# A change to a kernel

A Trainium2 kernel in raw Bass. Each change is traced through the code before it is run; then its result is given, and at the end why.

## The inputs

From the reference program:

~~~python
kernel_name = 'mk_gnn_resnorm_d2_gnn_r64_ab9b79'
~~~

The reference program's inputs, by name, type and shape:

~~~text
x: float32 [100000, 64]
src: int32 [50000]
dst: int32 [50000]
edge_attr_64: float32 [50000, 64]
edge_weight: float32 [50000]
edge_weight_n2: float32 [50000]
L0_gnn_W1: float32 [128, 128]
L0_gnn_b1: float32 [128]
L0_gnn_W2: float32 [128, 64]
L0_gnn_b2: float32 [64]
L1_gnn_Wq: float32 [4, 16, 16]
L1_gnn_Wk: float32 [4, 16, 16]
L1_gnn_Wv: float32 [4, 16, 16]
~~~

## The kernel

This version passes the check below.

~~~python
from contextlib import ExitStack
import concourse.bass as bass
from concourse import mybir
F32 = mybir.dt.float32
BF16 = mybir.dt.bfloat16
I32 = mybir.dt.int32
ALU = mybir.AluOpType
ACT = mybir.ActivationFunctionType
AX_X = mybir.AxisListType.X
P = 128
G = 4
C = 10
GROUPS = [(0, 4), (4, 4), (8, 2)]
EPS = 1e-5
def build(nc, x, src, dst, edge_attr, edge_w, edge_w2, W1, b1, W2, b2, Wq, Wk, Wv, out):
    N, F = x.shape
    E = edge_attr.shape[0]
    HID = W1.shape[1]
    HEADS, FH, _ = Wq.shape
    SB = E // P // G
    T = SB * G
    TF = E // P - T
    TL = T + TF
    TAIL = E - P * TL
    assert 0 < TF < G and 0 < TAIL < P
    CHUNKS = N // P // (2 * C) * 2
    COLS = CHUNKS * C
    REST = (N - P * COLS) // C
    assert REST * C == N - P * COLS and 0 < REST <= 32 and CHUNKS % 4 == 2
    SPARE = G * P
    CF = C * F
    agg_src = nc.dram_tensor("agg_src", (N + SPARE, F), F32).ap()
    agg_dst = nc.dram_tensor("agg_dst", (N + SPARE, F), F32).ap()
    agg = [agg_src, agg_dst]
    x1 = nc.dram_tensor("x1", (N, F), F32).ap()
    acc = nc.dram_tensor("acc", (N + SPARE, F), F32).ap()
    def main_nodes(a):
        return a[0:P * COLS, :].rearrange("(p j) f -> p (j f)", p=P)
    def rest_nodes(a):
        return a[P * COLS:N, :].rearrange("(p j) f -> p (j f)", p=REST)
    def is_rest(q):
        return isinstance(q, int) and q == CHUNKS
    def rows(q):
        return REST if is_rest(q) else P
    def chunk_of(a, q):
        return rest_nodes(a) if is_rest(q) else main_nodes(a)[:, bass.ds(q * CF, CF)]
    def is_tail(k):
        return isinstance(k, int) and k == SB
    def tiles(k):
        return TF + 1 if is_tail(k) else G
    def cols(table, k):
        return table[:, T:TL + 1] if is_tail(k) else table[:, bass.ds(k * G, G)]
    ZR = 16
    ZW = (N + SPARE) * F // P // ZR
    assert ZW * P * ZR == (N + SPARE) * F and ZW >= G * F
    with ExitStack() as ctx:
        def sb(name, shape, dt=F32):
            return ctx.enter_context(nc.sbuf_tensor(name, shape, dt))
        def sem(name):
            return ctx.enter_context(nc.semaphore(name))
        def slots_of(make, name, *args, slots=2):
            return [make(f"{name}{n}", *args) for n in range(slots)]
        def for_chains(make, name, *args, slots=2):
            return [slots_of(make, f"{name}{c}_", *args, slots=slots) for c in "sd"]
        zeros = sb("zeros", [P, ZW])
        ident = sb("ident", [P, P])
        earlier = sb("earlier", [P, G * P])
        w1 = sb("w1", [2 * F, HID])
        w2 = sb("w2", [HID, F])
        b1c = sb("b1c", [HID, 1])
        b2r = sb("b2r", [P, F])
        wqkv = sb("wqkv", [F, 3 * F])
        eps = sb("eps", [P, 1])
        idx_i = [sb("src_i", [P, TL + 1], I32), sb("dst_i", [P, TL + 1], I32)]
        idx_f = [sb("src_f", [P, TL + 1]), sb("dst_f", [P, TL + 1])]
        to_spare = [sb("src_spare", [P, TL + 1]), sb("dst_spare", [P, TL + 1])]
        spare_i = sb("spare_i", [P, G], I32)
        spare_f = sb("spare_f", [P, G])
        ew = sb("ew", [P, TL + 1])
        ew2 = sb("ew2", [P, TL + 1])
        weight = sb("weight", [P, TL + 1])
        attr = slots_of(sb, "attr", [P, G * F])
        col = for_chains(sb, "col", [P, G], slots=4)
        same = for_chains(sb, "same", [P, G * G * P], BF16)
        parts = slots_of(sb, "parts", [P, 3, G * F], BF16)
        left = slots_of(sb, "left", [P, G * F])
        rank = for_chains(sb, "rank", [P, G])
        move = for_chains(sb, "move", [P, G], slots=4)
        target = for_chains(sb, "target", [P, G], I32, slots=4)
        pay = for_chains(sb, "pay", [P, G * F], slots=4)
        gidx = slots_of(sb, "gidx", [P, G], I32, slots=4)
        xg = slots_of(sb, "xg", [P, G * F], slots=4)
        xgT = slots_of(sb, "xgT", [F, G * P])
        k_sb = slots_of(sb, "k_sb", [P, G * F])
        qk = slots_of(sb, "qk", [P, G * F])
        alpha = slots_of(sb, "alpha", [P, G * HEADS])
        alpha_w = slots_of(sb, "alpha_w", [P, G * HEADS])
        msg = slots_of(sb, "msg", [P, G * F])
        x_in = slots_of(sb, "x_in", [P, CF], slots=4)
        as_in = slots_of(sb, "as_in", [P, CF], slots=4)
        ad_in = slots_of(sb, "ad_in", [P, CF], slots=4)
        xa = slots_of(sb, "xa", [P, C * 2 * F])
        xb = slots_of(sb, "xb", [P, CF], slots=4)
        xaT = slots_of(sb, "xaT", [2 * F, 4 * P])
        hT = slots_of(sb, "hT", [HID, 4 * P])
        res = slots_of(sb, "res", [P, CF])
        dev = slots_of(sb, "dev", [P, CF], slots=4)
        sq = slots_of(sb, "sq", [P, CF])
        total = slots_of(sb, "total", [P, C])
        sqsum = slots_of(sb, "sqsum", [P, C])
        std = slots_of(sb, "std", [P, C])
        rstd = slots_of(sb, "rstd", [P, C])
        y_out = slots_of(sb, "y_out", [P, CF], slots=4)
        pairs = [ctx.enter_context(nc.psum_tensor(f"pair{b}", [P, 1024], F32)) for b in range(4)]
        banks = [pairs[b // 2][:, b % 2 * 512:b % 2 * 512 + 512] for b in range(8)]
        row_ps = [[banks[0], banks[1]], [banks[2], banks[3]]]
        sum_ps = [[banks[4], banks[5]], [banks[6], banks[7]]]
        QKV = 256
        qkv_ps = [pairs[1][:, 0:G * QKV].rearrange("p (g f) -> p g f", f=QKV),
                  pairs[3][:, 0:G * QKV].rearrange("p (g f) -> p g f", f=QKV)]
        xgT_ps = [pairs[1][0:F, 0:G * P], pairs[3][0:F, 0:G * P]]
        xaT_ps = banks[0:2]
        h_ps = banks[2:4]
        y_ps = [banks[4:6], banks[6:8]]
        HALF = C // 2
        S = {name: sem(name) for name in (
            "zero_made zeroed dense_consts idx_loaded filled ident_made mask_made spare_made table_step tables_made "
            "wqkv_zero wqkv_loaded eps_made "
            "a_x_copied a_prepped a_turned a_turn_sb a_h a_h_sb a_y a_res a_sum a_dev a_sq a_sqsum a_std a_rstd a_out "
            "attr_high attr_left attr_mid attr_split msg_high msg_left msg_mid msg_split "
            "m_gidx m_turned m_turn_sb m_qkv m_k_sb m_qk m_alpha m_alpha_w m_msg "
            "f_sum f_dev f_sq f_sqsum f_std f_rstd f_out").split()}
        attr_in = slots_of(sem, "attr_in")
        a_in = slots_of(sem, "a_in", slots=4)
        a_stored = slots_of(sem, "a_stored", slots=4)
        m_got = slots_of(sem, "m_got")
        f_in = slots_of(sem, "f_in", slots=4)
        f_stored = slots_of(sem, "f_stored", slots=4)
        chain = [{n: sem(f"{n}_{c}") for n in
                  ("col", "row", "same", "moved", "target", "sum", "pay", "scatter", "landed")}
                 for c in ("s1", "d1", "s2")]
        block = ctx.enter_context(nc.Block())
        def at(i, off):
            return 4 * i + off, off % 2, 2 * i + off // 2
        def exists(step, last):
            return not isinstance(step, int) or 0 <= step <= last
        def reuse(eng, semaphore, count):
            if not isinstance(count, int) or count > 0:
                eng.wait_ge(semaphore, count)
        def v3(tile, n, inner=F):
            return tile.rearrange("p (c f) -> p c f", f=inner)
        @block.sync
        def _(sp):
            for table, a in ((idx_i[0], src), (idx_i[1], dst), (ew, edge_w), (ew2, edge_w2)):
                for n, lo, hi in ((P, 0, T), (P, T, TL), (TAIL, TL, TL + 1)):
                    sp.dma_start(table[0:n, lo:hi], a[P * lo:P * lo + n * (hi - lo)].rearrange(
                        "(p t) -> p t", p=n)).then_inc(S["idx_loaded"], 16)
            sp.wait_ge(S["zero_made"], 1)
            for a in agg:
                sp.dma_start(a.rearrange("n f -> (n f)").rearrange("(p r w) -> p r w", p=P, r=ZR),
                             zeros[:, :].unsqueeze(1).to_broadcast([P, ZR, ZW])).then_inc(S["zeroed"], 16)
            sp.dma_start(acc[N:N + SPARE, :].rearrange("(p g) f -> p (g f)", p=P),
                         zeros[:, 0:G * F]).then_inc(S["zeroed"], 16)
            sp.dma_start(w1[:, :], W1).then_inc(S["dense_consts"], 16)
            sp.dma_start(w2[:, :], W2).then_inc(S["dense_consts"], 16)
            sp.dma_start(b1c[:, :], b1.rearrange("(h o) -> h o", o=1)).then_inc(S["dense_consts"], 16)
            sp.dma_start(b2r[:, :], b2.rearrange("(o f) -> o f", o=1).to_broadcast([P, F])).then_inc(S["dense_consts"], 16)
            sp.wait_ge(S["wqkv_zero"], 1)
            for n, w in enumerate((Wq, Wk, Wv)):
                for h in range(HEADS):
                    sp.dma_start(wqkv[h * FH:(h + 1) * FH, n * F + h * FH:n * F + (h + 1) * FH],
                                 w[h]).then_inc(S["wqkv_loaded"], 16)
            attr_main = edge_attr[0:P * T, :].rearrange("(p t) f -> p (t f)", p=P)
            def load_attr(i, off):
                k, s, _ = at(i, off)
                reuse(sp, S["attr_split"], k - 1)
                if is_tail(k):
                    sp.dma_start(attr[s][:, 0:TF * F], edge_attr[P * T:P * TL, :].rearrange(
                        "(p t) f -> p (t f)", p=P)).then_inc(attr_in[s], 16)
                    sp.dma_start(attr[s][0:TAIL, TF * F:(TF + 1) * F], edge_attr[P * TL:E, :]).then_inc(attr_in[s], 16)
                else:
                    sp.dma_start(attr[s][:, :], attr_main[:, bass.ds(k * G * F, G * F)]).then_inc(attr_in[s], 16)
            for n in range(4):
                load_attr(0, n)
            with sp.Fori(1, SB // 4) as i:
                for n in range(4):
                    load_attr(i, n)
            for k in range(SB // 4 * 4, SB + 1):
                load_attr(0, k)
            sp.wait_ge(chain[0]["scatter"], 16 * (TL + 1))
            sp.wait_ge(chain[1]["scatter"], 16 * (TL + 1))
            def load_nodes(i, off):
                q, s, _ = at(i, off)
                reuse(sp, S["a_x_copied"], q - 3)
                reuse(sp, S["a_prepped"], q - 3)
                for tile, a in ((x_in, x), (as_in, agg_src), (ad_in, agg_dst)):
                    sp.dma_start(tile[off % 4][0:rows(q), :], chunk_of(a, q)).then_inc(a_in[off % 4], 16)
            for n in range(8):
                load_nodes(0, n)
            with sp.Fori(2, CHUNKS // 4) as i:
                for n in range(4):
                    load_nodes(i, n)
            for q in range(CHUNKS // 4 * 4, CHUNKS + 1):
                load_nodes(0, q)
            sp.wait_ge(chain[2]["scatter"], 16 * (TL + 1))
            def load_acc(i, off):
                q, s, _ = at(i, off)
                reuse(sp, S["f_dev"], q - 3)
                sp.dma_start(x_in[off % 4][0:rows(q), :], chunk_of(acc, q)).then_inc(f_in[off % 4], 16)
            for n in range(8):
                load_acc(0, n)
            with sp.Fori(2, CHUNKS // 4) as i:
                for n in range(4):
                    load_acc(i, n)
            for q in range(CHUNKS // 4 * 4, CHUNKS + 1):
                load_acc(0, q)
            for s in range(4):
                sp.wait_ge(f_stored[s], 16 * ((CHUNKS - s) // 4 + 1))
        @block.gpsimd
        def _(pool):
            nc.gpsimd.memset(ident[:, :], 0.0).then_inc(S["filled"], 1)
            nc.gpsimd.memset(earlier[:, :], 1.0).then_inc(S["filled"], 1)
            pool.wait_ge(S["filled"], 2)
            nc.gpsimd.affine_select(out=ident[:, :], in_=ident[:, :], compare_op=ALU.not_equal, fill=1.0, base=0,
                                    pattern=[[-1, P]], channel_multiplier=1).then_inc(S["ident_made"], 1)
            own = earlier[:, (G - 1) * P:G * P]
            nc.gpsimd.affine_select(out=own, in_=own, compare_op=ALU.is_ge, fill=0.0, base=0,
                                    pattern=[[-1, P]], channel_multiplier=1).then_inc(S["mask_made"], 1)
            nc.gpsimd.iota(spare_i[:, :], pattern=[[P, G]], base=N, channel_multiplier=1).then_inc(S["spare_made"], 1)
            def scatter(ch, dest, c, i, off):
                k, s, _ = at(i, off)
                sm = chain[ch]
                pool.wait_ge(sm["pay"], k + 1)
                if not isinstance(k, int) or k > 0:
                    pool.wait_ge(sm["scatter"], 16 * G * k)
                    pool.sem_inc(sm["landed"], 1)
                for g in range(tiles(k)):
                    nc.gpsimd.indirect_dma_start(
                        dest[:, :], bass.IndirectOffsetOnAxis(ap=target[c][off % 4][:, g:g + 1], axis=0),
                        pay[c][off % 4][:, g * F:(g + 1) * F], None, compute_op=ALU.add).then_inc(sm["scatter"], 16)
            def sums_step(i, off):
                for c in (0, 1):
                    scatter(c, agg[c], c, i, off)
            pool.wait_ge(S["zeroed"], 48)
            for n in range(4):
                sums_step(0, n)
            with pool.Fori(1, SB // 4) as i:
                for n in range(4):
                    sums_step(i, n)
            for k in range(SB // 4 * 4, SB + 1):
                sums_step(0, k)
            def prep(i, off):
                q, s, m = at(i, off)
                n = rows(q)
                pool.wait_ge(a_in[off % 4], 48 * (i + off // 4 + 1))
                reuse(pool, S["a_turned"], 3 * (q - 1))
                nc.gpsimd.tensor_tensor(xa[s][0:n, :].rearrange("p (c f) -> p c f", c=C)[:, :, F:2 * F],
                                        v3(as_in[off % 4][0:n, :], n), v3(ad_in[off % 4][0:n, :], n), ALU.add)
                reuse(pool, S["a_res"], q - 3)
                nc.gpsimd.tensor_tensor(v3(xb[off % 4][0:n, :], n), v3(x_in[off % 4][0:n, :], n),
                                        b2r[0:n, :].unsqueeze(1).to_broadcast([n, C, F]),
                                        ALU.add).then_inc(S["a_prepped"], 1)
            def scale(pre, stored, per_store, i, off):
                q, s, m = at(i, off)
                n = rows(q)
                pool.wait_ge(S[pre + "rstd"], q + 1)
                reuse(pool, stored[off % 4], per_store * (i + off // 4))
                nc.gpsimd.tensor_tensor(v3(y_out[off % 4][0:n, :], n), v3(dev[off % 4][0:n, :], n),
                                        rstd[s][0:n, :].unsqueeze(2).to_broadcast([n, C, F]),
                                        ALU.mult).then_inc(S[pre + "out"], 1)
            def dense_step(i, off):
                if exists(at(i, off)[0], CHUNKS):
                    prep(i, off)
                if exists(at(i, off - 3)[0], CHUNKS):
                    scale("a_", a_stored, 32, i, off - 3)
            pool.wait_ge(S["dense_consts"], 64)
            for n in range(8):
                dense_step(0, n)
            with pool.Fori(2, CHUNKS // 4) as i:
                for n in range(4):
                    dense_step(i, n)
            for q in range(CHUNKS // 4 * 4, CHUNKS + 4):
                dense_step(0, q)
            def gather(i, off):
                k, s, m = at(i, off)
                for g in range(tiles(k)):
                    n = TAIL if is_tail(k) and g == TF else P
                    nc.gpsimd.indirect_dma_start(
                        xg[off % 4][0:n, g * F:(g + 1) * F], None, x1[:, :],
                        bass.IndirectOffsetOnAxis(ap=gidx[off % 4][0:n, g:g + 1], axis=0)).then_inc(m_got[s], 16)
            def attend_step(i, off):
                k = at(i, off)[0]
                if exists(k, SB):
                    pool.wait_ge(S["m_gidx"], k + 1)
                if exists(at(i, off - 3)[0], SB):
                    scatter(2, acc, 0, i, off - 3)
                if exists(k, SB):
                    gather(i, off)
            for s in range(4):
                pool.wait_ge(a_stored[s], 32 * ((CHUNKS - s) // 4 + 1))
            for n in range(4):
                attend_step(0, n)
            with pool.Fori(1, SB // 4) as i:
                for n in range(4):
                    attend_step(i, n)
            for k in range(SB // 4 * 4, SB + 4):
                attend_step(0, k)
            def last_step(i, off):
                if exists(at(i, off - 2)[0], CHUNKS):
                    scale("f_", f_stored, 16, i, off - 2)
            for n in range(2, 8):
                last_step(0, n)
            with pool.Fori(2, CHUNKS // 4) as i:
                for n in range(4):
                    last_step(i, n)
            for q in range(CHUNKS // 4 * 4, CHUNKS + 3):
                last_step(0, q)
        @block.scalar
        def _(act):
            def stage_col(ch, c, i, off):
                k, s, _ = at(i, off)
                reuse(act, chain[ch]["target"], k - 3)
                nc.scalar.copy(col[c][off % 4][:, 0:tiles(k)], cols(idx_f[c], k)).then_inc(chain[ch]["col"], 1)
            def copy_pay(ch, c, i, off):
                k, s, _ = at(i, off)
                act.wait_ge(chain[ch]["sum"], k + 1)
                act.wait_ge(chain[ch]["target"], k + 1)
                reuse(act, chain[ch]["landed"], k - 3)
                w = tiles(k) * F
                nc.scalar.copy(pay[c][off % 4][:, 0:w], sum_ps[c][s][:, 0:w]).then_inc(chain[ch]["pay"], 1)
            def sums_step(i, off):
                for c in (0, 1):
                    if exists(at(i, off)[0], SB):
                        stage_col(c, c, i, off)
                for c in (0, 1):
                    if exists(at(i, off - 1)[0], SB):
                        copy_pay(c, c, i, off - 1)
            act.wait_ge(S["tables_made"], 1)
            for n in range(4):
                sums_step(0, n)
            with act.Fori(1, SB // 4) as i:
                for n in range(4):
                    sums_step(i, n)
            for k in range(SB // 4 * 4, SB + 2):
                sums_step(0, k)
            def copy_turned(i, n3):
                q, g, u = 4 * i + n3 // 3, n3 % 3, n3 % 2
                w = GROUPS[g][1] * rows(q)
                act.wait_ge(S["a_turned"], 3 * q + g + 1)
                reuse(act, S["a_h"], 3 * q + g - 1)
                nc.scalar.copy(xaT[u][:, 0:w], xaT_ps[u][:, 0:w]).then_inc(S["a_turn_sb"], 1)
            def relu(i, n3):
                q, g, u = 4 * i + n3 // 3, n3 % 3, n3 % 2
                if not exists(q, CHUNKS):
                    return
                w = GROUPS[g][1] * rows(q)
                act.wait_ge(S["a_h"], 3 * q + g + 1)
                reuse(act, S["a_y"], 3 * q + g - 1)
                nc.scalar.activation(hT[u][:, 0:w], h_ps[u][:, 0:w], ACT.Relu,
                                     bias=b1c[:, 0:1]).then_inc(S["a_h_sb"], 1)
            def square(pre, i, off):
                q, s, _ = at(i, off)
                if not exists(q, CHUNKS):
                    return
                n = rows(q)
                act.wait_ge(S[pre + "dev"], q + 1)
                reuse(act, S[pre + "sqsum"], q - 1)
                nc.scalar.activation(sq[s][0:n, :], dev[off % 4][0:n, :], ACT.Square).then_inc(S[pre + "sq"], 1)
            def root(pre, i, off):
                q, s, _ = at(i, off)
                if not exists(q, CHUNKS):
                    return
                n = rows(q)
                act.wait_ge(S[pre + "sqsum"], q + 1)
                reuse(act, S[pre + "rstd"], q - 1)
                nc.scalar.activation(std[s][0:n, :], sqsum[s][0:n, :], ACT.Sqrt, scale=1.0 / F,
                                     bias=eps[0:n, 0:1]).then_inc(S[pre + "std"], 1)
            def store(pre, dests, stored, i, off):
                q, s, _ = at(i, off)
                if not exists(q, CHUNKS):
                    return
                act.wait_ge(S[pre + "out"], q + 1)
                for dest in dests:
                    act.dma_start(chunk_of(dest, q), y_out[off % 4][0:rows(q), :]).then_inc(stored[off % 4], 16)
            def dense_step(i, off):
                here = exists(at(i, off)[0], CHUNKS)
                for g in range(3):
                    if here:
                        copy_turned(i, 3 * off + g)
                    relu(i, 3 * off + g - 1)
                    if g == 0:
                        square("a_", i, off - 2)
                root("a_", i, off - 2)
                store("a_", (x1, acc), a_stored, i, off - 3)
            act.wait_ge(S["dense_consts"], 64)
            act.wait_ge(S["eps_made"], 1)
            for n in range(8):
                dense_step(0, n)
            with act.Fori(2, CHUNKS // 4) as i:
                for n in range(4):
                    dense_step(i, n)
            for q in range(CHUNKS // 4 * 4, CHUNKS + 4):
                dense_step(0, q)
            def stage_gather(i, off):
                k, s, m = at(i, off)
                reuse(act, m_got[s], 16 * G * m)
                reuse(act, S["m_turned"], k - 3)
                nc.scalar.copy(gidx[off % 4][:, 0:tiles(k)], cols(idx_f[1], k)).then_inc(S["m_gidx"], 1)
            def copy_edges(i, off):
                k, s, _ = at(i, off)
                w = tiles(k)
                act.wait_ge(S["m_turned"], k + 1)
                reuse(act, S["m_qkv"], k - 1)
                nc.scalar.copy(xgT[s][:, 0:w * P], xgT_ps[s][:, 0:w * P]).then_inc(S["m_turn_sb"], 1)
                act.wait_ge(S["m_qkv"], k + 1)
                reuse(act, S["m_qk"], k - 1)
                nc.scalar.copy(v3(k_sb[s][:, 0:w * F], P), qkv_ps[s][:, 0:w, F:2 * F]).then_inc(S["m_k_sb"], 1)
            def attend_step(i, off):
                if exists(at(i, off)[0], SB):
                    stage_col(2, 0, i, off)
                if exists(at(i, off + 2)[0], SB):
                    stage_gather(i, off + 2)
                if exists(at(i, off)[0], SB):
                    copy_edges(i, off)
                if exists(at(i, off - 1)[0], SB):
                    copy_pay(2, 0, i, off - 1)
            stage_gather(0, 0)
            stage_gather(0, 1)
            for n in range(4):
                attend_step(0, n)
            with act.Fori(1, SB // 4 - 1) as i:
                for n in range(4):
                    attend_step(i, n)
            for k in range(SB // 4 * 4 - 4, SB + 2):
                attend_step(0, k)
            def last_step(i, off):
                root("f_", i, off - 1)
                square("f_", i, off)
                store("f_", (out,), f_stored, i, off - 2)
            for n in range(8):
                last_step(0, n)
            with act.Fori(2, CHUNKS // 4) as i:
                for n in range(4):
                    last_step(i, n)
            for q in range(CHUNKS // 4 * 4, CHUNKS + 3):
                last_step(0, q)
        @block.tensor
        def _(pe):
            def turn_cols(ch, c, i, off):
                k, s, _ = at(i, off)
                pe.wait_ge(chain[ch]["col"], k + 1)
                reuse(pe, chain[ch]["same"], k - 1)
                for g in range(tiles(k)):
                    last = nc.tensor.transpose(row_ps[c][s][:, g * P:(g + 1) * P],
                                               col[c][off % 4][:, g:g + 1].to_broadcast([P, P]), ident[:, :])
                last.then_inc(chain[ch]["row"], 1)
            def sum_same(ch, c, i, off):
                k, s, _ = at(i, off)
                pe.wait_ge(chain[ch]["same"], k + 1)
                reuse(pe, chain[ch]["pay"], k - 1)
                for a in range(tiles(k)):
                    for b in range(a, tiles(k)):
                        at_b = b * G * P + a * P
                        for part in range(3):
                            last = nc.tensor.matmul(sum_ps[c][s][:, a * F:(a + 1) * F],
                                                    same[c][s][:, at_b:at_b + P],
                                                    parts[s][:, part, b * F:(b + 1) * F],
                                                    start=(b == a and part == 0),
                                                    stop=(b == tiles(k) - 1 and part == 2))
                last.then_inc(chain[ch]["sum"], 1)
            def sums_step(i, off):
                for c in (0, 1):
                    if exists(at(i, off)[0], SB):
                        turn_cols(c, c, i, off)
                if exists(at(i, off - 1)[0], SB):
                    pe.wait_ge(S["attr_split"], at(i, off - 1)[0] + 1)
                    for c in (0, 1):
                        sum_same(c, c, i, off - 1)
            pe.wait_ge(S["ident_made"], 1)
            for n in range(4):
                sums_step(0, n)
            with pe.Fori(1, SB // 4) as i:
                for n in range(4):
                    sums_step(i, n)
            for k in range(SB // 4 * 4, SB + 2):
                sums_step(0, k)
            def turn_nodes(i, n3):
                q, g, u = 4 * i + n3 // 3, n3 % 3, n3 % 2
                if not exists(q, CHUNKS):
                    return
                s, n = (n3 // 3) % 2, rows(q)
                if g == 0:
                    pe.wait_ge(S["a_x_copied"], q + 1)
                    pe.wait_ge(S["a_prepped"], q + 1)
                reuse(pe, S["a_turn_sb"], 3 * q + g - 1)
                c0, nc_ = GROUPS[g]
                for c in range(nc_):
                    last = nc.tensor.transpose(xaT_ps[u][:, c * n:(c + 1) * n],
                                               xa[s][0:n, (c0 + c) * 2 * F:(c0 + c + 1) * 2 * F], ident[0:n, 0:n])
                last.then_inc(S["a_turned"], 1)
            def hidden(i, n3):
                q, g, u = 4 * i + n3 // 3, n3 % 3, n3 % 2
                if not exists(q, CHUNKS):
                    return
                w = GROUPS[g][1] * rows(q)
                pe.wait_ge(S["a_turn_sb"], 3 * q + g + 1)
                reuse(pe, S["a_h_sb"], 3 * q + g - 1)
                nc.tensor.matmul(h_ps[u][:, 0:w], w1[:, :], xaT[u][:, 0:w], start=True,
                                 stop=True).then_inc(S["a_h"], 1)
            def project(i, n3):
                q, g, u = 4 * i + n3 // 3, n3 % 3, n3 % 2
                if not exists(q, CHUNKS):
                    return
                s, n = (n3 // 3) % 2, rows(q)
                pe.wait_ge(S["a_h_sb"], 3 * q + g + 1)
                if g == 0:
                    reuse(pe, S["a_res"], q - 1)
                c0, nc_ = GROUPS[g]
                for c in range(nc_):
                    half, at_c = (c0 + c) // HALF, (c0 + c) % HALF * F
                    last = nc.tensor.matmul(y_ps[s][half][0:n, at_c:at_c + F], hT[u][:, c * n:(c + 1) * n],
                                            w2[:, :], start=True, stop=True)
                last.then_inc(S["a_y"], 1)
            def dense_step(i, off):
                for g in range(3):
                    turn_nodes(i, 3 * off + g)
                    hidden(i, 3 * off + g - 1)
                    project(i, 3 * off + g - 2)
            pe.wait_ge(S["dense_consts"], 64)
            for n in range(8):
                dense_step(0, n)
            with pe.Fori(2, CHUNKS // 4) as i:
                for n in range(4):
                    dense_step(i, n)
            for q in range(CHUNKS // 4 * 4, CHUNKS + 2):
                dense_step(0, q)
            def turn_edges(i, off):
                k, s, m = at(i, off)
                for g in range(tiles(k)):
                    last = nc.tensor.transpose(xgT_ps[s][:, g * P:(g + 1) * P], xg[off % 4][:, g * F:(g + 1) * F],
                                               ident[:, :])
                last.then_inc(S["m_turned"], 1)
            def project_edges(i, off):
                k, s, m = at(i, off)
                pe.wait_ge(S["m_turn_sb"], k + 1)
                for g in range(tiles(k)):
                    last = nc.tensor.matmul(qkv_ps[s][:, g, 0:3 * F], xgT[s][:, g * P:(g + 1) * P], wqkv[:, :],
                                            start=True, stop=True)
                last.then_inc(S["m_qkv"], 1)
            def attend_step(i, off):
                k, s, m = at(i, off)
                if exists(k, SB):
                    pe.wait_ge(m_got[s], 16 * G * m + 16 * tiles(k))
                    reuse(pe, S["m_msg"], k - 1)
                    turn_cols(2, 0, i, off)
                    turn_edges(i, off)
                if exists(at(i, off - 1)[0], SB):
                    pe.wait_ge(S["msg_split"], at(i, off - 1)[0] + 1)
                    sum_same(2, 0, i, off - 1)
                if exists(k, SB):
                    project_edges(i, off)
            pe.wait_ge(S["wqkv_loaded"], 16 * 3 * HEADS)
            for n in range(4):
                attend_step(0, n)
            with pe.Fori(1, SB // 4) as i:
                for n in range(4):
                    attend_step(i, n)
            for k in range(SB // 4 * 4, SB + 2):
                attend_step(0, k)
        @block.vector
        def _(dve):
            nc.vector.memset(zeros[:, :], 0.0).then_inc(S["zero_made"], 1)
            nc.vector.memset(wqkv[:, :], 0.0).then_inc(S["wqkv_zero"], 1)
            nc.vector.memset(eps[:, :], EPS).then_inc(S["eps_made"], 1)
            nc.vector.memset(weight[:, TL:TL + 1], 0.0)
            dve.wait_ge(S["spare_made"], 1)
            nc.vector.tensor_copy(spare_f[:, :], spare_i[:, :]).then_inc(S["table_step"], 1)
            dve.wait_ge(S["table_step"], 1)
            dve.wait_ge(S["idx_loaded"], 16 * 12)
            for c in (0, 1):
                nc.vector.tensor_copy(idx_f[c][:, 0:TL], idx_i[c][:, 0:TL])
                nc.vector.tensor_copy(idx_f[c][:, TL:TL + 1], spare_f[:, TF:TF + 1]).then_inc(S["table_step"], 1)
            dve.wait_ge(S["table_step"], 3)
            for c in (0, 1):
                nc.vector.tensor_copy(idx_f[c][0:TAIL, TL:TL + 1],
                                      idx_i[c][0:TAIL, TL:TL + 1]).then_inc(S["table_step"], 1)
            for n, lo, hi in ((P, 0, TL), (TAIL, TL, TL + 1)):
                nc.vector.scalar_tensor_tensor(out=weight[0:n, lo:hi], in0=ew[0:n, lo:hi], scalar=float(FH) ** -0.5,
                                               in1=ew2[0:n, lo:hi], op0=ALU.mult, op1=ALU.mult)
            dve.wait_ge(S["table_step"], 5)
            for c in (0, 1):
                nc.vector.tensor_tensor(to_spare[c][:, 0:T].rearrange("p (k g) -> p k g", g=G),
                                        spare_f[:, :].unsqueeze(1).to_broadcast([P, SB, G]),
                                        idx_f[c][:, 0:T].rearrange("p (k g) -> p k g", g=G), ALU.subtract)
                last = nc.vector.tensor_tensor(to_spare[c][:, T:TL + 1], spare_f[:, 0:TF + 1],
                                               idx_f[c][:, T:TL + 1], ALU.subtract)
            last.then_inc(S["tables_made"], 1)
            dve.wait_ge(S["tables_made"], 1)
            dve.wait_ge(S["mask_made"], 1)
            def compare(ch, c, i, off):
                k, s, _ = at(i, off)
                sm, t = chain[ch], tiles(k)
                dve.wait_ge(sm["row"], k + 1)
                reuse(dve, sm["sum"], k - 1)
                for b in range(t):
                    w = (b + 1) * P
                    last = nc.vector.scalar_tensor_tensor(
                        out=same[c][s][:, b * G * P:b * G * P + w], in0=row_ps[c][s][:, 0:w],
                        scalar=col[c][off % 4][:, b:b + 1], in1=earlier[:, G * P - w:G * P],
                        op0=ALU.is_equal, op1=ALU.mult, accum_out=rank[c][s][:, b:b + 1])
                last.then_inc(sm["same"], 1)
                dve.wait_ge(sm["same"], k + 1)
                nc.vector.scalar_tensor_tensor(out=move[c][off % 4][:, 0:t], in0=rank[c][s][:, 0:t], scalar=1.5,
                                               in1=cols(to_spare[c], k), op0=ALU.is_gt,
                                               op1=ALU.mult).then_inc(sm["moved"], 1)
                dve.wait_ge(sm["moved"], k + 1)
                reuse(dve, sm["landed"], k - 3)
                nc.vector.tensor_tensor(target[c][off % 4][:, 0:t], move[c][off % 4][:, 0:t], col[c][off % 4][:, 0:t],
                                        ALU.add).then_inc(sm["target"], 1)
            def split(name, value, i, off):
                k, s, _ = at(i, off)
                w = tiles(k) * F
                high, mid, low = (parts[s][:, part, 0:w] for part in range(3))
                nc.vector.tensor_copy(high, value[s][:, 0:w]).then_inc(S[name + "_high"], 1)
                dve.wait_ge(S[name + "_high"], k + 1)
                nc.vector.tensor_tensor(left[s][:, 0:w], value[s][:, 0:w], high, ALU.subtract).then_inc(S[name + "_left"], 1)
                dve.wait_ge(S[name + "_left"], k + 1)
                nc.vector.tensor_copy(mid, left[s][:, 0:w]).then_inc(S[name + "_mid"], 1)
                dve.wait_ge(S[name + "_mid"], k + 1)
                nc.vector.tensor_tensor(low, left[s][:, 0:w], mid, ALU.subtract).then_inc(S[name + "_split"], 1)
            def sums_step(i, off):
                k, s, m = at(i, off)
                dve.wait_ge(attr_in[s], 16 * (m + 1) + 16 * is_tail(k))
                for c in (0, 1):
                    reuse(dve, chain[c]["sum"], k - 1)
                split("attr", attr, i, off)
                for c in (0, 1):
                    compare(c, c, i, off)
            for n in range(4):
                sums_step(0, n)
            with dve.Fori(1, SB // 4) as i:
                for n in range(4):
                    sums_step(i, n)
            for k in range(SB // 4 * 4, SB + 1):
                sums_step(0, k)
            def deviate(pre, value, i, off):
                q, s, _ = at(i, off)
                n = rows(q)
                nc.vector.tensor_reduce(total[s][0:n, :], v3(value[0:n, :], n), AX_X,
                                        ALU.add).then_inc(S[pre + "sum"], 1)
                dve.wait_ge(S[pre + "sum"], q + 1)
                reuse(dve, S[pre + "out"], q - 3)
                nc.vector.scalar_tensor_tensor(out=v3(dev[off % 4][0:n, :], n),
                                               in0=total[s][0:n, :].unsqueeze(2).to_broadcast([n, C, F]),
                                               scalar=-1.0 / F, in1=v3(value[0:n, :], n), op0=ALU.mult,
                                               op1=ALU.add).then_inc(S[pre + "dev"], 1)
            def sum_squares(pre, i, off):
                q, s, _ = at(i, off)
                if not exists(q, CHUNKS):
                    return
                n = rows(q)
                dve.wait_ge(S[pre + "sq"], q + 1)
                nc.vector.tensor_reduce(sqsum[s][0:n, :], v3(sq[s][0:n, :], n), AX_X,
                                        ALU.add).then_inc(S[pre + "sqsum"], 1)
            def invert(pre, i, off):
                q, s, _ = at(i, off)
                if not exists(q, CHUNKS):
                    return
                n = rows(q)
                dve.wait_ge(S[pre + "std"], q + 1)
                nc.vector.reciprocal(rstd[s][0:n, :], std[s][0:n, :]).then_inc(S[pre + "rstd"], 1)
            def copy_x(i, off):
                q, s, m = at(i, off)
                n = rows(q)
                dve.wait_ge(a_in[off % 4], 48 * (i + off // 4 + 1))
                reuse(dve, S["a_turned"], 3 * (q - 1))
                nc.vector.tensor_copy(xa[s][0:n, :].rearrange("p (c f) -> p c f", c=C)[:, :, 0:F],
                               v3(x_in[off % 4][0:n, :], n)).then_inc(S["a_x_copied"], 1)
            def dense_step(i, off):
                if exists(at(i, off + 2)[0], CHUNKS):
                    copy_x(i, off + 2)
                sum_squares("a_", i, off - 1)
                q, s, _ = at(i, off)
                if exists(q, CHUNKS):
                    n = rows(q)
                    dve.wait_ge(S["a_prepped"], q + 1)
                    dve.wait_ge(S["a_y"], 3 * q + 3)
                    for half in (0, 1):
                        lo = half * HALF * F
                        last = nc.vector.tensor_tensor(res[s][0:n, lo:lo + HALF * F], y_ps[s][half][0:n, 0:HALF * F],
                                                       xb[off % 4][0:n, lo:lo + HALF * F], ALU.add)
                    last.then_inc(S["a_res"], 1)
                    dve.wait_ge(S["a_res"], q + 1)
                    deviate("a_", res[s], i, off)
                invert("a_", i, off - 1)
            copy_x(0, 0)
            copy_x(0, 1)
            for n in range(8):
                dense_step(0, n)
            with dve.Fori(2, CHUNKS // 4) as i:
                for n in range(4):
                    dense_step(i, n)
            for q in range(CHUNKS // 4 * 4, CHUNKS + 2):
                dense_step(0, q)
            def message(i, off):
                k, s, _ = at(i, off)
                t = tiles(k)
                dve.wait_ge(S["m_k_sb"], k + 1)
                nc.vector.tensor_tensor(v3(qk[s][:, 0:t * F], P),
                                        qkv_ps[s][:, 0:t, 0:F],
                                        v3(k_sb[s][:, 0:t * F], P), ALU.mult).then_inc(S["m_qk"], 1)
                dve.wait_ge(S["m_qk"], k + 1)
                nc.vector.tensor_reduce(alpha[s][:, 0:t * HEADS],
                                        qk[s][:, 0:t * F].rearrange("p (h f) -> p h f", f=FH), AX_X,
                                        ALU.add).then_inc(S["m_alpha"], 1)
                dve.wait_ge(S["m_alpha"], k + 1)
                nc.vector.tensor_tensor(alpha_w[s][:, 0:t * HEADS].rearrange("p (g h) -> p g h", h=HEADS),
                                        alpha[s][:, 0:t * HEADS].rearrange("p (g h) -> p g h", h=HEADS),
                                        cols(weight, k).unsqueeze(2).to_broadcast([P, t, HEADS]),
                                        ALU.mult).then_inc(S["m_alpha_w"], 1)
                dve.wait_ge(S["m_alpha_w"], k + 1)
                nc.vector.tensor_tensor(msg[s][:, 0:t * F].rearrange("p (g h f) -> p g h f", g=t, f=FH),
                                        qkv_ps[s][:, 0:t, 2 * F:3 * F].rearrange("p g (h f) -> p g h f", f=FH),
                                        alpha_w[s][:, 0:t * HEADS].rearrange("p (g h) -> p g h", h=HEADS)
                                        .unsqueeze(3).to_broadcast([P, t, HEADS, FH]),
                                        ALU.mult).then_inc(S["m_msg"], 1)
            def attend_step(i, off):
                compare(2, 0, i, off)
                message(i, off)
                dve.wait_ge(S["m_msg"], at(i, off)[0] + 1)
                split("msg", msg, i, off)
            for n in range(4):
                attend_step(0, n)
            with dve.Fori(1, SB // 4) as i:
                for n in range(4):
                    attend_step(i, n)
            for k in range(SB // 4 * 4, SB + 1):
                attend_step(0, k)
            def last_step(i, off):
                q, s, m = at(i, off)
                sum_squares("f_", i, off - 1)
                if exists(q, CHUNKS):
                    dve.wait_ge(f_in[off % 4], 16 * (i + off // 4 + 1))
                    deviate("f_", x_in[off % 4], i, off)
                invert("f_", i, off - 1)
            for n in range(8):
                last_step(0, n)
            with dve.Fori(2, CHUNKS // 4) as i:
                for n in range(4):
                    last_step(i, n)
            for q in range(CHUNKS // 4 * 4, CHUNKS + 3):
                last_step(0, q)
_INS = ["x", "src", "dst", "edge_attr_64", "edge_weight", "edge_weight_n2", "L0_gnn_W1", "L0_gnn_b1", "L0_gnn_W2",
        "L0_gnn_b2", "L1_gnn_Wq", "L1_gnn_Wk", "L1_gnn_Wv"]
def kernel(**inputs):
    import numpy as _np
    import concourse.bacc as _bacc
    from concourse import mybir as _mybir
    from concourse.bass_utils import run_bass_kernel_spmd as _run
    nc = _bacc.Bacc("TRN2", target_bir_lowering=False, num_devices=1)
    arrays, args = {}, []
    for name in _INS:
        a = _np.ascontiguousarray(inputs[name])
        arrays[f"in_{name}"] = a
        args.append(nc.dram_tensor(f"in_{name}", a.shape, _mybir.dt.from_np(a.dtype), kind="ExternalInput").ap())
    out = nc.dram_tensor("out_0", inputs["x"].shape, _mybir.dt.float32, kind="ExternalOutput").ap()
    build(nc, *args, out)
    r = _run(nc, [arrays], core_ids=[0])
    return r.results[0]["out_0"]
~~~

## The check

Each version is built for the chip and then run in the instruction-level simulator with its race detector on. The run must end, and the outputs must be finite and agree with the reference within bounds. A version can fail by a data race, a semaphore race, a deadlock, NaN or inf, wrong values, a read of memory that it has not written, or a refusal by the build. The simulator fills memory that was never written with NaN and refuses most reads of bytes that still belong to an earlier tile. The race detector takes semaphore waits and drains, with what follows from them, as order. Queue order serves between TensorE's matmuls and transposes, except in the row-tile case below; on another engine it does not order a compute instruction's write after an earlier compute instruction's read, whatever the distance. It also counts as data races, when nothing orders them, two engines on one PSUM bank and 32-partition quadrant, reads included; two matmuls from different row tiles of one tiling mode into one bank and quadrant; and two Pool instructions in which different Q7 cores both read or both write the same 16 partitions, the cores being counted from each operand's start partition. A wait on an engine's compute instruction covers its earlier compute instructions. Most reads of SBUF or PSUM bytes last written under another tensor's name are refused, padding included.

## Change 1, to the kernel above

~~~diff
--- before.py
+++ after.py
@@ -109,7 +109,7 @@
         total = slots_of(sb, "total", [P, C])
         sqsum = slots_of(sb, "sqsum", [P, C])
         std = slots_of(sb, "std", [P, C])
-        rstd = slots_of(sb, "rstd", [P, C])
+        rstd = slots_of(sb, "rstd", [P, C], slots=4)
         y_out = slots_of(sb, "y_out", [P, CF], slots=4)
         pairs = [ctx.enter_context(nc.psum_tensor(f"pair{b}", [P, 1024], F32)) for b in range(4)]
         banks = [pairs[b // 2][:, b % 2 * 512:b % 2 * 512 + 512] for b in range(8)]
@@ -266,7 +266,7 @@
                 pool.wait_ge(S[pre + "rstd"], q + 1)
                 reuse(pool, stored[off % 4], per_store * (i + off // 4))
                 nc.gpsimd.tensor_tensor(v3(y_out[off % 4][0:n, :], n), v3(dev[off % 4][0:n, :], n),
-                                        rstd[s][0:n, :].unsqueeze(2).to_broadcast([n, C, F]),
+                                        rstd[off % 4][0:n, :].unsqueeze(2).to_broadcast([n, C, F]),
                                         ALU.mult).then_inc(S[pre + "out"], 1)
             def dense_step(i, off):
                 if exists(at(i, off)[0], CHUNKS):
@@ -434,15 +434,15 @@
             for k in range(SB // 4 * 4 - 4, SB + 2):
                 attend_step(0, k)
             def last_step(i, off):
+                square("f_", i, off)
                 root("f_", i, off - 1)
-                square("f_", i, off)
-                store("f_", (out,), f_stored, i, off - 2)
+                store("f_", (out,), f_stored, i, off - 3)
             for n in range(8):
                 last_step(0, n)
             with act.Fori(2, CHUNKS // 4) as i:
                 for n in range(4):
                     last_step(i, n)
-            for q in range(CHUNKS // 4 * 4, CHUNKS + 3):
+            for q in range(CHUNKS // 4 * 4, CHUNKS + 4):
                 last_step(0, q)
         @block.tensor
         def _(pe):
@@ -668,7 +668,8 @@
                     return
                 n = rows(q)
                 dve.wait_ge(S[pre + "std"], q + 1)
-                nc.vector.reciprocal(rstd[s][0:n, :], std[s][0:n, :]).then_inc(S[pre + "rstd"], 1)
+                reuse(dve, S[pre + "out"], q - 3)
+                nc.vector.reciprocal(rstd[off % 4][0:n, :], std[s][0:n, :]).then_inc(S[pre + "rstd"], 1)
             def copy_x(i, off):
                 q, s, m = at(i, off)
                 n = rows(q)
@@ -738,11 +739,11 @@
                 attend_step(0, k)
             def last_step(i, off):
                 q, s, m = at(i, off)
-                sum_squares("f_", i, off - 1)
                 if exists(q, CHUNKS):
                     dve.wait_ge(f_in[off % 4], 16 * (i + off // 4 + 1))
                     deviate("f_", x_in[off % 4], i, off)
-                invert("f_", i, off - 1)
+                sum_squares("f_", i, off - 1)
+                invert("f_", i, off - 2)
             for n in range(8):
                 last_step(0, n)
             with dve.Fori(2, CHUNKS // 4) as i:
~~~

### Trace

1. The diff by hunk.
   - `rstd` goes from two to four slots of `[P, C]` fp32.
   - Pool `scale` reads `rstd[off % 4]`, in both the `a_` and `f_` phases.
   - ScalarE `last_step` becomes square(n), root(n-1), store(n-3), and its epilogue runs one step further.
   - VectorE `invert` adds `reuse(dve, S[pre + "out"], q - 3)` and writes `rstd[off % 4]`, in both phases.
   - VectorE `last_step` becomes deviate(n), sum_squares(n-1), invert(n-2). No bank or semaphore is added.

2. Slot indices of `rstd`. Since q = 4i+off, `off % 4` equals q % 4, negative offsets included: `scale("a_", ..., i, off - 3)` with i=2, off=0 has q=5, and -3 % 4 = 1. `invert("f_", i, off - 2)` with i=2, off=1 has q=7, and -1 % 4 = 3; Pool reads the same slot for q=7. There are only two users and both changed, so writer and reader agree. Growth is two 40-byte rows per partition before padding, too small to need a sum. Operand shapes and engines are as before.

3. Is `rstd[q%4]` overwritten while Pool still reads it? The last reader is scale(q-4), whose increment brings `out` to q-3. invert(q) waits for exactly that. For q=4 the count is 1, scale(0). For q=3 it is 0 and skipped, as slot 3 is fresh in that phase. At q=CHUNKS the wait is CHUNKS-3, scale(CHUNKS-4). Inside the loop the count is an expression, so the wait is always emitted. Only Pool increments `out`. The reuse closes.

4. Does that wait lock the `a_` phase? VectorE step n has already waited in deviate(n) for `a_out >= n-3`; invert(n-1) asks n-4, which is weaker. At n=CHUNKS+1 there is no deviate, and invert(CHUNKS) asks CHUNKS-3, meaning scale(CHUNKS-4), at Pool step CHUNKS-1. That scale needs invert(CHUNKS-4), several VectorE steps back. No cycle.

5. Phase change: could f_ invert(0) overwrite `rstd[0]` under an `a_` scale? Before attending, Pool waits on all four `a_stored`; each store was issued after ScalarE waited `a_out >= q+1`. Pool's later scatters complete before SP passes `chain[2]["scatter"]` and loads `acc`, and VectorE waits `f_in`. All `a_` reads precede; `dev` and `y_out` are covered by the same path.

6. Cycle test of the `f_` phase.
   - VectorE step n: deviate(n) needs scale(n-4); sum_squares(n-1) needs square(n-1); invert(n-2) needs root(n-2) and scale(n-6).
   - ScalarE step n: square(n) needs deviate(n) and sum_squares(n-2); root(n-1) needs sum_squares(n-1) and invert(n-3); store(n-3) needs scale(n-3).
   - Pool: scale(q) needs invert(q) and store(q-4).
   
   First trips: deviate(0), then square(0); VectorE step 1 does deviate(1), sum_squares(0); ScalarE step 1 does square(1), root(0). VectorE step 2 does deviate(2), sum_squares(1), invert(0); Pool scale(0); ScalarE step 3 stores 0. Step 4: deviate(4) needs `f_out >= 1`, that is scale(0), available since VectorE step 2.
   
   Middle, n=9: deviate(9) needs scale(5), which needs invert(5) at VectorE step 7 and store(1) at ScalarE step 4. Then sum_squares(8) needs square(8) from ScalarE step 8, and invert(7) needs root(7), also step 8. ScalarE step 9 needs deviate(9), sum_squares(8) and invert(6), the latter at VectorE step 8, and store(6) needs scale(6), unlocked by that same invert. Every edge points back or to an earlier place in the step.

7. Two-slot buffers under the new order.
   - `sqsum`: sum_squares(n-1) overwrites what root(n-3) read. In step n-1, invert(n-3) waited `f_std >= n-2`, which covers that root. For n=3 this is sum_squares(2) after invert(0), which waited root(0). Closed with exactly the distance needed.
   - `sq`: square(n) overwrites what sum_squares(n-2) read, and waits `f_sqsum >= n-1`.
   - `std`: root(q) overwrites what invert(q-2) read, and waits `f_rstd >= q-1`.

8. `total` lost the sum_squares wait directly ahead of deviate. Queue order on VectorE would not order reduce(n) after the read by deviate(n-2). The previous step's sum_squares(n-2) waited `f_sq >= n-1`, hence square(n-2), which waited `f_dev >= n-1`: that read is finished. For n=2, sum_squares(0) waited square(0), which waited deviate(0). The Trainium skill warns (VectorE perf modes page) that DRAIN is no fence for a same-engine read-after-write; here `f_sum >= q+1` still stands between the reduce and its use.

9. `dev` has four slots. deviate(q) waits `f_out >= q-3`, scale(q-4), which itself followed rstd, std, sqsum and square(q-4). Both readers are finished. `x_in` is reloaded only after `f_dev >= q-3`, unchanged.

10. `y_out`: scale(q) waits on store(q-4) through `f_stored[q%4]`. With q=4, the value is 16*(0+1)=16, met by store(0). The store's index `(off-3) % 4` names the same slot, and at most one store per semaphore is outstanding because the next scale waits for it.

11. Ends of the loops. CHUNKS % 4 == 2, so epilogues begin at CHUNKS-2. ScalarE: prologue stores up to 4, loop starts with store 5, and the epilogue's last step CHUNKS+3 stores CHUNKS. VectorE's last step is CHUNKS+2, giving invert(CHUNKS); sum_squares(CHUNKS) falls at CHUNKS+1. Pool's last step CHUNKS+2 scales CHUNKS. Absent q values return through `exists`. Rest rows use `rows(q)` with q an integer in every epilogue. SP's final `f_stored` totals are all reached.

12. Weighing: arithmetic and data are unchanged, only order and slots differ. The riskiest new access is sum_squares(n-1) overwriting `sqsum` after the delayed invert; `dve.wait_ge(S[pre + "std"], q + 1)` in invert(n-3) closes it. The next riskiest, the four-slot `rstd` write, is closed by the added `out` wait. No fault was found, so a pass is the forecast.

Verdict before the run: it passes the check (chance of passing: 95 in 100).

### Result

The version passed the check.

## Why change 1 passed

A near version failed with a data race:

~~~text
RaceCondition: Single-core race (core 0)
WRITE(rstd1) without proper synchronization with prior op READ(rstd1) which is Pool instruction #1887, but this WRITE is only synchronized with Pool instructions through #1886.
Prior Instruction I-1152 :  PL TensorTensor wait:S[f_stored3]>=288 out=[dt.float32@y_out3_set:[[640, 128], [1, 640]]] in=[dt.float32@dev3_set:[[640, 128], [1, 640]], dt.float32@rstd1_set:[[10, 128], [1, 10], [0, 64]]] op=AluOpType.mult  update:S[f_out]++1
Current Instruction I-5285 : DVE Reciprocal wait:S[f_std]>=78 out=[dt.float32@rstd1_set:[[10, 128], [1, 10]]] in=[dt.float32@std1_set:[[10, 128], [1, 10]]]  update:S[f_rstd]++1
~~~

From that version to this one:

~~~diff
--- before.py
+++ after.py
@@ -110,5 +110,5 @@
         sqsum = slots_of(sb, "sqsum", [P, C])
         std = slots_of(sb, "std", [P, C])
-        rstd = slots_of(sb, "rstd", [P, C])
+        rstd = slots_of(sb, "rstd", [P, C], slots=4)
         y_out = slots_of(sb, "y_out", [P, CF], slots=4)
         pairs = [ctx.enter_context(nc.psum_tensor(f"pair{b}", [P, 1024], F32)) for b in range(4)]
@@ -267,5 +267,5 @@
                 reuse(pool, stored[off % 4], per_store * (i + off // 4))
                 nc.gpsimd.tensor_tensor(v3(y_out[off % 4][0:n, :], n), v3(dev[off % 4][0:n, :], n),
-                                        rstd[s][0:n, :].unsqueeze(2).to_broadcast([n, C, F]),
+                                        rstd[off % 4][0:n, :].unsqueeze(2).to_broadcast([n, C, F]),
                                         ALU.mult).then_inc(S[pre + "out"], 1)
             def dense_step(i, off):
@@ -669,5 +669,6 @@
                 n = rows(q)
                 dve.wait_ge(S[pre + "std"], q + 1)
-                nc.vector.reciprocal(rstd[s][0:n, :], std[s][0:n, :]).then_inc(S[pre + "rstd"], 1)
+                reuse(dve, S[pre + "out"], q - 3)
+                nc.vector.reciprocal(rstd[off % 4][0:n, :], std[s][0:n, :]).then_inc(S[pre + "rstd"], 1)
             def copy_x(i, off):
                 q, s, m = at(i, off)
~~~

The schedule change delays ScalarE's store to `off - 3` and VectorE's `invert` to `off - 2`. In the kernel before the change, `invert(q)` waited on `root(q)`. ScalarE had already issued `store(q-2)`, which waits on `scale(q-2)`, the last reader of that two-slot `rstd`. With `store("f_", (out,), f_stored, i, off - 3)`, `root(q)` follows only `store(q-3)`. In the steady state `deviate(q+2)` still waits for `scale(q-2)`, but past CHUNKS there is no `deviate`.

The near run hits that tail. `wait:S[f_std]>=78` on `rstd1` is `invert(77)`. The read with `dev3` and `f_stored3>=288` (16*18) is `scale(75)`. CHUNKS must be 78: were there a `deviate(79)`, it would have waited `f_out >= 76` and covered `scale(75)`, and CHUNKS % 4 == 2. So step 79 has no `deviate`, and `deviate(78)` waited `f_out >= 75`. Order therefore reached only `scale(74)`, matching "through #1886".

The rule comes from the message and the check: one engine's write needs a wait that covers another engine's earlier read.

With four slots, `invert(q)` overwrites what `scale(q-4)` read. The added `reuse(dve, S[pre + "out"], q - 3)` orders exactly that. `deviate(q)`, earlier on VectorE, waits for the same count, and `store(q-3)` before `root(q)` covers it too. By the code, then, four slots alone appear sufficient (not run).

On a chip. No chip run of this version is shown, and a pass in the simulator leaves that open.

The trace in hindsight. The forecast was right. Step 3 decided it: `invert(q)` waits for `out` at q-3, which covers `scale(q-4)`, the last reader of slot q%4. Steps 6 and 7 close the cycle test and the two-slot `sqsum`, `sq` and `std`. The trace did not work out that two slots fail in the tail, where `deviate` no longer runs, or that in the `f_` phase too `deviate(q)` already implies the added wait; step 4 noted this only for the `a_` phase. The pass settles, for the simulator, the doubts over deadlock, the phase change, `total` and the loop ends.

To carry over. When pipeline stages are shifted, recheck each rotating buffer's overwrite against its last reader in the epilogue too, since a wait inside a stage that has already ended there no longer protects the buffer.
